# Two masked graph-attention layers with layer normalisation and residual additions

A Trainium2 kernel in raw Bass, and a series of changes to it. Each change is traced through the code, then its result is given.

The kernel keeps the 6144 × 128 node features in SBUF as 48 row tiles and runs two attention layers over them, with a middle block that projects the second layer's keys and values and fills `col_valid`. For each row tile of a layer the sync engine loads its adjacency rows, GpSimd fills `scores` with the masked value, VectorE writes the unmasked scores and normalises them, ScalarE takes the exponential and copies the transposes out of PSUM, and PE transposes the weights and accumulates 48 matmuls into `out_ps`. A row's 6144 columns are handled as 12 chunks of 512, with `sc_ps`, `tp_ps` and `p_t` double-buffered. Semaphores that rise per row or per chunk order the engines, and `Chain` makes VectorE wait on its own previous instruction.

## The reference

~~~python
import numpy as np
import jax
import jax.numpy as jnp
def _softmax(x, axis=-1):
    return jax.nn.softmax(x, axis=axis)
def _gelu(x):
    return jax.nn.gelu(x, approximate=True)
def _silu(x):
    return jax.nn.silu(x)
def _sigmoid(x):
    return jax.nn.sigmoid(x)
def _layernorm(x, axis=-1, eps=1e-05):
    m = jnp.mean(x, axis=axis, keepdims=True)
    v = jnp.var(x, axis=axis, keepdims=True)
    return (x - m) / jnp.sqrt(v + eps)
def _scatter_add(tgt, idx, src, axis=0):
    return tgt.at[idx].add(src)
def _segment_sum(src, seg, n):
    return jax.ops.segment_sum(src, seg, n)
kernel_name = 'mk_adj_preln_d2_adj_r2_2c888b'
def setup_inputs(seed: int=0):
    np.random.seed(seed)
    _w = jnp.asarray
    def _rec_inputs():
        import jax
        import jax.numpy as jnp
        _gk = jax.random.key(seed)
        x = -0.001003 + 1 * jax.random.normal(jax.random.fold_in(_gk, 1), (6144, 128), jnp.float32)
        _a = jax.random.bernoulli(jax.random.fold_in(_gk, 2), 0.000325521, (6144, 6144))
        adj = _a.astype(jnp.int32)
        return (x, adj)
    x, adj = _rec_inputs()
    def _L0_gnn_setup():
        import jax, jax.numpy as jnp
        import numpy as np
        M = 6144
        N = 6144
        D = 128
        TEMPERATURE = 0.07
        NEG_PAD = jnp.float32(-2 ** 32 + 1)
        key = jax.random.key(seed)
        k1, k2, k3, k4 = jax.random.split(key, 4)
        xx_anchor = jax.random.normal(k1, (M, D), dtype=jnp.float32)
        inp = jax.random.normal(k2, (N, D), dtype=jnp.float32)
        adj = (jax.random.uniform(k3, (M, N)) < 0.002).astype(jnp.int32)
        limit = jnp.sqrt(6.0 / (D + D)).astype(jnp.float32)
        weight = jax.random.uniform(k4, (D, D), minval=-limit, maxval=limit, dtype=jnp.float32)
        return {'xx_anchor': xx_anchor, 'input': inp, 'adj': adj, 'weight': weight}
    _L0_gnn_all = _L0_gnn_setup()
    _L0_gnn_in = {k: v for k, v in _L0_gnn_all.items() if k in ('input', 'weight')}
    del _L0_gnn_all
    def _L1_gnn_setup():
        import jax, jax.numpy as jnp
        import numpy as np
        N = 4096
        IN = 128
        OUT = 128
        THR = 0.0001
        ALPHA = 0.2
        NEG = -1000000000.0
        key = jax.random.key(seed)
        k1, k2, k3, k4 = jax.random.split(key, 4)
        inp = jax.random.normal(k1, (N, IN), jnp.float32)
        W = jax.random.normal(k2, (IN, OUT), jnp.float32) * (1.414 * np.sqrt(2.0 / (IN + OUT)))
        a = jax.random.normal(k3, (2 * OUT, 1), jnp.float32) * (1.414 * np.sqrt(2.0 / (2 * OUT + 1)))
        adj = jax.random.randint(k4, (N, N), 0, 2, jnp.int32)
        return {'input': inp, 'W': W, 'a': a, 'adj': adj, 'M': N}
    _L1_gnn_all = _L1_gnn_setup()
    _L1_gnn_in = {k: v for k, v in _L1_gnn_all.items() if k in ('W', 'a')}
    del _L1_gnn_all
    return {'x': x, 'adj': adj, 'L0_gnn_input': _L0_gnn_in['input'], 'L0_gnn_weight': _L0_gnn_in['weight'], 'L1_gnn_W': _L1_gnn_in['W'], 'L1_gnn_a': _L1_gnn_in['a']}
def reference(x, adj, L0_gnn_input, L0_gnn_weight, L1_gnn_W, L1_gnn_a):
    import jax
    import jax.numpy as jnp
    def _L0_gnn_ref(xx_anchor, input, adj, weight):
        import jax, jax.numpy as jnp
        import numpy as np
        M = 6144
        N = 6144
        D = 128
        TEMPERATURE = 0.07
        NEG_PAD = jnp.float32(-2 ** 32 + 1)
        anchor_adj = jnp.einsum('md,de,ne->mn', xx_anchor, weight, input)
        scores = jnp.where(adj > 0, anchor_adj, NEG_PAD)
        atten = jax.nn.softmax(scores / TEMPERATURE, axis=1)
        return atten @ input
    def _L1_gnn_ref(input, W, a, adj, M):
        import jax, jax.numpy as jnp
        import numpy as np
        N = 4096
        IN = 128
        OUT = 128
        THR = 0.0001
        ALPHA = 0.2
        NEG = -1000000000.0
        h = input @ W
        a_src = a[:OUT, 0]
        a_dst = a[OUT:, 0]
        e = jax.nn.leaky_relu((h[:M] @ a_src)[:, None] + (h @ a_dst)[None, :], negative_slope=ALPHA)
        valid = (adj[:M] > 0) & (h.sum(axis=1) != 0)[None, :]
        att = jax.nn.softmax(jnp.where(valid, e, NEG), axis=1)
        att = jnp.where(valid, att, 0.0)
        L = valid.sum(axis=1).astype(h.dtype)
        top = att.max(axis=1)
        attention = jnp.where(att >= THR, att, 0.0) * L[:, None]
        attention = jnp.where((top > THR)[:, None], attention, 0.0)
        h_prime = attention @ h
        return jax.nn.elu(h[:M] + h_prime)
    h = jnp.maximum(_layernorm(x, axis=-1), 0.0)
    x = x + _L0_gnn_ref(h, L0_gnn_input, adj, L0_gnn_weight)
    h = jnp.maximum(_layernorm(x, axis=-1), 0.0)
    x = x + _L1_gnn_ref(h, L1_gnn_W, L1_gnn_a, adj, 6144)
    return x
_drawn_inputs = setup_inputs
def setup_inputs(seed=0):
    import zlib
    import numpy as np
    out = dict(_drawn_inputs(seed))
    spreads = {}
    factors = {}
    for name, (base, spread) in spreads.items():
        noise = np.random.default_rng([zlib.crc32(name.encode()), seed]).standard_normal(out[name].shape)
        drawn = base * np.exp(spread * noise) if base else spread * noise
        out[name] = jnp.asarray(drawn.astype(out[name].dtype))
    for name, factor in factors.items():
        out[name] = (out[name] * factor).astype(out[name].dtype)
    return out
~~~

## The kernel

This version passes the check below.

~~~python
import concourse.bass as bass
from concourse import mybir
from contextlib import ExitStack
F32 = mybir.dt.float32
I32 = mybir.dt.int32
U8 = mybir.dt.uint8
ALU = mybir.AluOpType
ACT = mybir.ActivationFunctionType
AX = mybir.AxisListType.X
P = 128
EPS = 1e-5
TEMPERATURE = 0.07
NEG_PAD = float(-2 ** 32 + 1)
NEG = -1000000000.0
THR = 0.0001
ALPHA = 0.2
RSQRT_SEED = float(0x5F3759DF)
class Chain:
    def __init__(self, eng, sem):
        self.eng, self.sem, self.n = eng, sem, 0
    def __call__(self, ins):
        self.n += 1
        ins.then_inc(self.sem, 1)
        self.eng.wait_ge(self.sem, self.n)
    def step(self):
        self.n += 1
        self.eng.sem_inc(self.sem, 1)
        self.eng.wait_ge(self.sem, self.n)
    def reset(self):
        self.eng.sem_clear(self.sem)
        self.n = 0
def rsqrt(nc, link, y, var, tmp, half):
    link(nc.vector.tensor_scalar(half, var, 0.5, None, ALU.mult))
    link(nc.vector.tensor_scalar(y.bitcast(I32), var.bitcast(I32), -0.5, RSQRT_SEED, ALU.mult, ALU.add))
    for _ in range(4):
        link(nc.vector.tensor_tensor(tmp, y, y, ALU.mult))
        link(nc.vector.tensor_tensor(tmp, tmp, half, ALU.mult))
        link(nc.vector.tensor_scalar(tmp, tmp, -1.0, 1.5, ALU.mult, ALU.add))
        link(nc.vector.tensor_tensor(y, y, tmp, ALU.mult))
def dense_path(nc, x, adj, inp, w0, w1, a, out):
    N, D = x.shape
    T = N // P
    C = 512
    NC = N // C
    Q = C // P
    x_v = x.rearrange("(t p) d -> p t d", p=P)
    inp_v = inp.rearrange("(t p) d -> p t d", p=P)
    out_v = out.rearrange("(t p) d -> p t d", p=P)
    a_v = a.rearrange("(k d) o -> d (k o)", k=2)
    with ExitStack() as ctx:
        def sb(name, shape, dt=F32):
            return ctx.enter_context(nc.sbuf_tensor("d_" + name, shape, dt))
        def sem(name):
            return ctx.enter_context(nc.semaphore("d_" + name))
        x_all = sb("x_all", [P, T, D])
        key_in = sb("key_in", [P, D])
        values = sb("values", [P, T, D])
        keys_t = sb("keys_t", [P, N])
        col_valid = sb("col_valid", [P, N], U8)
        adj_sb = sb("adj", [P, N], I32)
        mask = sb("mask", [P, N], U8)
        scores = sb("scores", [P, N])
        w_sb = sb("w", [P, 2, D])
        a_sb = sb("a", [P, 2])
        a_dst_b = sb("a_dst_b", [P, P])
        ones = sb("ones", [P, P])
        ident = sb("ident", [P, P])
        zero_c = sb("zero_c", [P, 1])
        stats = sb("stats", [P, 6])
        mv = sb("mv", [P, 2])
        rstd = sb("rstd", [P, 1])
        nt1 = sb("nt1", [P, 1])
        nt2 = sb("nt2", [P, 1])
        shift = sb("shift", [P, 1])
        hid = sb("hid", [P, D])
        hid_t = sb("hid_t", [P, P])
        proj_t = sb("proj_t", [P, P])
        src_all = sb("src_all", [P, T])
        dst_c = sb("dst_c", [P, P])
        leak = sb("leak", [P, 2, C])
        row_max = sb("row_max", [P, 1])
        row_sum = sb("row_sum", [P, 1])
        recip = sb("recip", [P, 1])
        top = sb("top", [P, 1])
        n_valid = sb("n_valid", [P, 1])
        factor = sb("factor", [P, 1])
        z = sb("z", [P, D])
        zneg = sb("zneg", [P, D])
        p_t = sb("p_t", [P, 2, C])
        def pb(name):
            return ctx.enter_context(nc.psum_tensor("d_" + name, [P, C], F32))
        sc_ps = [pb("sc0"), pb("sc1")]
        tp_ps = [pb("tp0"), pb("tp1")]
        out_ps = pb("out_ps")
        sm_ps = pb("sm_ps")
        loaded, chain = sem("loaded"), sem("chain")
        ident_z, ident_r, ones_r = sem("ident_z"), sem("ident_r"), sem("ones_r")
        bcast_r = sem("bcast_r")
        with nc.Block() as block:
            @block.sync
            def _(sp):
                sp.dma_start(x_all[:], x_v).then_inc(loaded, 16)
                sp.dma_start(values[:], inp_v).then_inc(loaded, 16)
                sp.dma_start(w_sb[:, 0, :], w0).then_inc(loaded, 16)
                sp.dma_start(w_sb[:, 1, :], w1).then_inc(loaded, 16)
                sp.dma_start(a_sb[:], a_v, allow_slow_non_contiguous=True).then_inc(loaded, 16)
                sp.wait_ge(loaded, 80)
            @block.gpsimd
            def _(pool):
                pool.memset(ident[:], 0.0).then_inc(ident_z, 1)
                pool.memset(ones[:], 1.0).then_inc(ones_r, 1)
                pool.memset(zero_c[:], 0.0)
                pool.wait_ge(ident_z, 1)
                pool.affine_select(out=ident[:], in_=ident[:], compare_op=ALU.not_equal, fill=1.0, base=0,
                                   pattern=[[-1, P]], channel_multiplier=1).then_inc(ident_r, 1)
            @block.vector
            def _(dve):
                dve.wait_ge(loaded, 80)
                dve.wait_ge(ones_r, 1)
                nc.vector.tensor_scalar(a_dst_b[:], ones[:], a_sb[:, 1:2], None, ALU.mult).then_inc(bcast_r, 1)
        def layer_norm_relu(link, xt):
            link(nc.vector.bn_stats(stats[:], xt))
            link(nc.vector.bn_aggr(mv[:], stats[:]))
            link(nc.vector.tensor_scalar(mv[:, 1:2], mv[:, 1:2], EPS, None, ALU.add))
            rsqrt(nc, link, rstd[:], mv[:, 1:2], nt1[:], nt2[:])
            link(nc.vector.tensor_scalar(hid[:], xt, mv[:, 0:1], rstd[:], ALU.subtract, ALU.mult))
            return nc.vector.tensor_scalar(hid[:], hid[:], 0.0, None, ALU.max)
        with nc.Block() as block:
            key_loaded, key_turned, key_kept = sem("key_loaded"), sem("key_turned"), sem("key_kept")
            @block.sync
            def _(sp):
                with sp.Fori(0, T) as t:
                    sp.wait_ge(key_turned, t)
                    sp.dma_start(key_in[:], inp_v[:, t, :]).then_inc(key_loaded, 16)
            @block.tensor
            def _(pe):
                pe.wait_ge(ident_r, 1)
                with pe.Fori(0, T) as t:
                    pe.wait_ge(key_loaded, t * 16 + 16)
                    pe.wait_ge(key_kept, t)
                    nc.tensor.transpose(tp_ps[0][:, 0:P], key_in[:], ident[:]).then_inc(key_turned, 1)
            @block.scalar
            def _(act):
                with act.Fori(0, T) as t:
                    act.wait_ge(key_turned, t + 1)
                    nc.scalar.copy(keys_t[:, bass.ds(t * P, P)], tp_ps[0][:, 0:P]).then_inc(key_kept, 1)
        def attention(layer):
            def lsem(name):
                return sem(f"{name}{layer}")
            adj_loaded, adj_used = lsem("adj_loaded"), lsem("adj_used")
            hid_r, hid_turned, hid_kept = lsem("hid_r"), lsem("hid_turned"), lsem("hid_kept")
            proj_r, proj_kept = lsem("proj_r"), lsem("proj_kept")
            score_r, score_used = lsem("score_r"), lsem("score_used")
            filled, centred, exp_r, weights_r = lsem("filled"), lsem("centred"), lsem("exp_r"), lsem("weights_r")
            turned, turned_kept, mixed = lsem("turned"), lsem("turned_kept"), lsem("mixed")
            pool_step = lsem("pool_step")
            z_r, e_r, row_done = lsem("z_r"), lsem("e_r"), lsem("row_done")
            with nc.Block() as block:
                @block.sync
                def _(sp):
                    with sp.Fori(0, T) as t:
                        sp.wait_ge(adj_used, t)
                        sp.dma_start(adj_sb[:], adj[bass.ds(t * P, P), :]).then_inc(adj_loaded, 16)
                @block.gpsimd
                def _(pool):
                    with pool.Fori(0, T) as t:
                        pool.wait_ge(mixed, t)
                        pool.sem_inc(pool_step, 1)
                        pool.wait_ge(pool_step, 1)
                        pool.memset(scores[:], NEG if layer else NEG_PAD).then_inc(filled, 1)
                        pool.sem_clear(pool_step)
                @block.vector
                def _(dve):
                    link = Chain(dve, chain)
                    with dve.Fori(0, T) as t:
                        xt = x_all[:, t, :]
                        if layer == 0:
                            layer_norm_relu(link, xt).then_inc(hid_r, 1)
                        dve.wait_ge(adj_loaded, t * 16 + 16)
                        if layer == 0:
                            link(nc.vector.tensor_scalar(mask[:], adj_sb[:], 0.0, None, ALU.is_gt))
                        else:
                            link(nc.vector.scalar_tensor_tensor(mask[:], adj_sb[:], 0.0, col_valid[:],
                                                                ALU.is_gt, ALU.mult, accum_out=n_valid[:]))
                        dve.sem_inc(adj_used, 1)
                        dve.wait_ge(filled, t + 1)
                        for c in range(NC):
                            cs = slice(c * C, (c + 1) * C)
                            if layer == 0:
                                dve.wait_ge(score_r, t * NC + (c + 1))
                                link.step()
                                s_new = sc_ps[c % 2][:]
                            else:
                                s_new = leak[:, c % 2, :]
                                link(nc.vector.tensor_scalar(s_new, keys_t[:, cs], src_now[:], None, ALU.add)
                                     if c else nc.vector.tensor_copy(src_now[:], src_all[:, bass.ds(t, 1)]))
                                if c == 0:
                                    link(nc.vector.tensor_scalar(s_new, keys_t[:, cs], src_now[:], None, ALU.add))
                                link(nc.vector.scalar_tensor_tensor(s_new, s_new, ALPHA, s_new, ALU.mult, ALU.max))
                            last = nc.vector.copy_predicated(scores[:, cs], mask[:, cs], s_new)
                            if layer == 0:
                                last.then_inc(score_used, 1)
                        if layer == 0:
                            dve.wait_ge(score_used, t * NC + NC)
                        else:
                            link(last)
                        link(nc.vector.reduce_max(row_max[:], scores[:], AX))
                        nc.vector.tensor_scalar(scores[:], scores[:], row_max[:], None,
                                                ALU.subtract).then_inc(centred, 1)
                        dve.wait_ge(exp_r, t + 1)
                        last = nc.vector.reciprocal(recip[:], row_sum[:])
                        link(last)
                        if layer:
                            link(nc.vector.tensor_scalar(scores[:], scores[:], recip[:], None, ALU.mult))
                            link(nc.vector.tensor_tensor(scores[:], scores[:], mask[:], ALU.mult))
                            link(nc.vector.reduce_max(top[:], scores[:], AX))
                            link(nc.vector.scalar_tensor_tensor(factor[:], top[:], THR, n_valid[:], ALU.is_gt, ALU.mult))
                            link(nc.vector.scalar_tensor_tensor(scores[:], scores[:], THR, scores[:],
                                                                ALU.is_ge, ALU.mult))
                            dve.sem_inc(weights_r, 1)
                        dve.wait_ge(mixed, t + 1)
                        if layer == 0:
                            link(nc.vector.scalar_tensor_tensor(xt, out_ps[:, 0:D], recip[:], xt, ALU.mult, ALU.add))
                        else:
                            link(nc.vector.scalar_tensor_tensor(z[:], out_ps[:, 0:D], factor[:], values[:, t, :],
                                                                ALU.mult, ALU.add))
                            nc.vector.tensor_scalar(zneg[:], z[:], 0.0, None, ALU.min).then_inc(z_r, 1)
                            link(nc.vector.tensor_scalar(z[:], z[:], 0.0, -1.0, ALU.max, ALU.add))
                            dve.wait_ge(e_r, t + 1)
                            link(nc.vector.tensor_tensor(z[:], z[:], zneg[:], ALU.add))
                            link(nc.vector.tensor_tensor(xt, xt, z[:], ALU.add))
                        dve.sem_inc(row_done, 1)
                        link.reset()
                @block.scalar
                def _(act):
                    with act.Fori(0, T) as t:
                        if layer == 0:
                            act.wait_ge(hid_turned, t + 1)
                            nc.scalar.copy(hid_t[:], sm_ps[:, 0:P]).then_inc(hid_kept, 1)
                            act.wait_ge(proj_r, t + 1)
                            nc.scalar.copy(proj_t[:], sm_ps[:, P:2 * P]).then_inc(proj_kept, 1)
                        act.wait_ge(centred, t + 1)
                        nc.scalar.activation(scores[:], scores[:], ACT.Exp, bias=zero_c[:],
                                             scale=1.0 if layer else 1.0 / TEMPERATURE,
                                             accum_out=row_sum[:]).then_inc(exp_r, 1)
                        for c in range(NC):
                            act.wait_ge(turned, t * NC + (c + 1))
                            nc.scalar.copy(p_t[:, c % 2, :], tp_ps[c % 2][:]).then_inc(turned_kept, 1)
                        if layer:
                            act.wait_ge(z_r, t + 1)
                            nc.scalar.activation(zneg[:], zneg[:], ACT.Exp, bias=zero_c[:], scale=1.0).then_inc(e_r, 1)
                @block.tensor
                def _(pe):
                    def mix(c):
                        for q in range(Q):
                            k = c * Q + q
                            last = nc.tensor.matmul(out_ps[:, 0:D], p_t[:, c % 2, q * P:(q + 1) * P], values[:, k, :],
                                                    start=(k == 0), stop=(k == T - 1))
                        return last
                    with pe.Fori(0, T) as t:
                        if layer == 0:
                            pe.wait_ge(hid_r, t + 1)
                            nc.tensor.transpose(sm_ps[:, 0:P], hid[:], ident[:]).then_inc(hid_turned, 1)
                            pe.wait_ge(hid_kept, t + 1)
                            nc.tensor.matmul(sm_ps[:, P:2 * P], w_sb[:, 0, :], hid_t[:],
                                             start=True, stop=True).then_inc(proj_r, 1)
                            pe.wait_ge(proj_kept, t + 1)
                            for c in range(NC):
                                if c >= 2:
                                    pe.wait_ge(score_used, t * NC + (c - 1))
                                nc.tensor.matmul(sc_ps[c % 2][:], proj_t[:], keys_t[:, c * C:(c + 1) * C],
                                                 start=True, stop=True).then_inc(score_r, 1)
                            pe.wait_ge(exp_r, t + 1)
                        else:
                            pe.wait_ge(weights_r, t + 1)
                        pe.wait_ge(row_done, t)
                        for c in range(NC):
                            if c >= 2:
                                pe.wait_ge(turned_kept, t * NC + (c - 1))
                            for q in range(Q):
                                k = c * Q + q
                                last = nc.tensor.transpose(tp_ps[c % 2][:, q * P:(q + 1) * P],
                                                           scores[:, k * P:(k + 1) * P], ident[:])
                            last.then_inc(turned, 1)
                            if c:
                                pe.wait_ge(turned_kept, t * NC + c)
                                mix(c - 1).then_inc(mixed_part, 1)
                        pe.wait_ge(turned_kept, t * NC + NC)
                        mix(NC - 1).then_inc(mixed, 1)
        mixed_part = sem("mixed_part")
        src_now = sb("src_now", [P, 1])
        attention(0)
        hid_r, hid_turned, hid_kept = sem("hid_r"), sem("hid_turned"), sem("hid_kept")
        both_r, both_kept, parts_r, parts_kept = sem("both_r"), sem("both_kept"), sem("parts_r"), sem("parts_kept")
        valid_kept = sem("valid_kept")
        with nc.Block() as block:
            @block.vector
            def _(dve):
                link = Chain(dve, chain)
                with dve.Fori(0, T) as t:
                    layer_norm_relu(link, x_all[:, t, :]).then_inc(hid_r, 1)
                    dve.wait_ge(parts_r, t + 1)
                    link(nc.vector.tensor_scalar(col_valid[:, bass.ds(t * P, P)], out_ps[:, 0:P], 0.0, None,
                                                 ALU.not_equal))
                    dve.sem_inc(valid_kept, 1)
                    link.reset()
            @block.tensor
            def _(pe):
                pe.wait_ge(bcast_r, 1)
                with pe.Fori(0, T) as t:
                    pe.wait_ge(hid_r, t + 1)
                    nc.tensor.transpose(tp_ps[0][:, 0:P], hid[:], ident[:]).then_inc(hid_turned, 1)
                    pe.wait_ge(hid_kept, t + 1)
                    nc.tensor.matmul(tp_ps[1][:, 0:P], hid_t[:], w_sb[:, 1, :], start=True, stop=True)
                    nc.tensor.matmul(tp_ps[1][:, P:2 * P], w_sb[:, 1, :], hid_t[:], start=True,
                                     stop=True).then_inc(both_r, 1)
                    pe.wait_ge(both_kept, 2 * t + 2)
                    pe.wait_ge(valid_kept, t)
                    nc.tensor.matmul(sm_ps[:, 0:P], a_dst_b[:], proj_t[:], start=True, stop=True)
                    nc.tensor.matmul(out_ps[:, 0:P], ones[:], proj_t[:], start=True, stop=True)
                    nc.tensor.matmul(sm_ps[:, 2 * P:2 * P + 1], proj_t[:], a_sb[:, 0:1], start=True,
                                     stop=True).then_inc(parts_r, 1)
            @block.scalar
            def _(act):
                with act.Fori(0, T) as t:
                    act.wait_ge(hid_turned, t + 1)
                    nc.scalar.copy(hid_t[:], tp_ps[0][:, 0:P]).then_inc(hid_kept, 1)
                    act.wait_ge(both_r, t + 1)
                    nc.scalar.copy(values[:, t, :], tp_ps[1][:, 0:P]).then_inc(both_kept, 1)
                    nc.scalar.copy(proj_t[:], tp_ps[1][:, P:2 * P]).then_inc(both_kept, 1)
                    act.wait_ge(parts_r, t + 1)
                    nc.scalar.copy(keys_t[:, bass.ds(t * P, P)], sm_ps[:, 0:P]).then_inc(parts_kept, 1)
                    nc.scalar.copy(src_all[:, bass.ds(t, 1)], sm_ps[:, 2 * P:2 * P + 1]).then_inc(parts_kept, 1)
                    act.wait_ge(parts_kept, 2 * t + 2)
        attention(1)
        stored = sem("stored")
        with nc.Block() as block:
            @block.sync
            def _(sp):
                sp.dma_start(out_v, x_all[:]).then_inc(stored, 16)
                sp.wait_ge(stored, 16)
INPUTS = ["x", "adj", "L0_gnn_input", "L0_gnn_weight", "L1_gnn_W", "L1_gnn_a"]
def kernel(**inputs):
    import numpy as np
    import concourse.bacc as bacc
    from concourse.bass_utils import run_bass_kernel_spmd
    nc = bacc.Bacc("TRN2", target_bir_lowering=False, num_devices=1)
    arrays, args = {}, []
    for name in INPUTS:
        array = np.ascontiguousarray(inputs[name])
        arrays["in_" + name] = array
        args.append(nc.dram_tensor("in_" + name, array.shape, mybir.dt.from_np(array.dtype), kind="ExternalInput").ap())
    out = nc.dram_tensor("out_x", arrays["in_x"].shape, F32, kind="ExternalOutput").ap()
    dense_path(nc, *args, out)
    result = run_bass_kernel_spmd(nc, [arrays], core_ids=[0])
    return result.results[0]["out_x"]
~~~

## The check

Each version is built for the chip and then run in the instruction-level simulator with its race detector on. The run must end, and the outputs must be finite and agree with the reference within bounds. A version can fail by a data race (a PSUM bank conflict among them), a semaphore race, a deadlock, NaN or inf, wrong values, a read of memory that it has not written, or a refusal by the build. The simulator fills memory that was never written with NaN and refuses most reads of bytes that still belong to an earlier tile.

## Change 1, to the kernel above

~~~diff
--- before.py
+++ after.py
@@ -300,7 +300,7 @@
                 with dve.Fori(0, T) as t:
                     layer_norm_relu(link, x_all[:, t, :]).then_inc(hid_r, 1)
                     dve.wait_ge(parts_r, t + 1)
-                    link(nc.vector.tensor_scalar(col_valid[:, bass.ds(t * P, P)], out_ps[:, 0:P], 0.0, None,
+                    link(nc.vector.tensor_scalar(col_valid[:, bass.ds(t * P, P)], sm_ps[:, P:2 * P], 0.0, None,
                                                  ALU.not_equal))
                     dve.sem_inc(valid_kept, 1)
                     link.reset()
@@ -317,7 +317,7 @@
                     pe.wait_ge(both_kept, 2 * t + 2)
                     pe.wait_ge(valid_kept, t)
                     nc.tensor.matmul(sm_ps[:, 0:P], a_dst_b[:], proj_t[:], start=True, stop=True)
-                    nc.tensor.matmul(out_ps[:, 0:P], ones[:], proj_t[:], start=True, stop=True)
+                    nc.tensor.matmul(sm_ps[:, P:2 * P], ones[:], proj_t[:], start=True, stop=True)
                     nc.tensor.matmul(sm_ps[:, 2 * P:2 * P + 1], proj_t[:], a_sb[:, 0:1], start=True,
                                      stop=True).then_inc(parts_r, 1)
             @block.scalar
~~~

The change moves the `ones` matmul's product, and the `tensor_scalar` read that fills `col_valid`, from `out_ps` to columns P to 2P of `sm_ps`. Two things are to be checked: whether PE rewrites `sm_ps` only after `valid_kept` and `parts_kept` cover all reads of the previous pass, and whether VectorE's read and ScalarE's copies, all released by `parts_r`, are kept from accessing one PSUM bank together.

PE writes all three products of a trip into `sm_ps` and raises `parts_r` on the last. VectorE raises `valid_kept` after `link` has waited for its read, and PE waits `pe.wait_ge(valid_kept, t)`. ScalarE ends each trip with `act.wait_ge(parts_kept, 2 * t + 2)` and raises `both_kept` for the next trip only behind that wait, so PE's wait on `both_kept` covers ScalarE's two copies. Rewrites of `sm_ps` are ordered behind every earlier read.

`sm_ps` is 128 × 512 in fp32, 2048 bytes per partition, which is one bank. When `parts_r` reaches t + 1, ScalarE copies `sm_ps[:, 0:P]` into `keys_t` and VectorE reads `sm_ps[:, P:2 * P]`, each on all four quadrants. VectorE waits on no `parts_kept`, and ScalarE waits on no `valid_kept`, so nothing separates the two reads. Disjoint columns do not help: the Trainium skill's page "PSUM — Partial Sum Buffer" counts a ScalarE read beside a VectorE read in one bank and quadrant as a collision. The two reads race.

Verdict: it fails with a data race.

Result: the version failed with a data race.

~~~text
PsumBankConflict: PSUM bank conflict (core 0): DVE READ(d_sm_ps) and the earlier Activation READ(d_sm_ps) both use PSUM bank 5, partitions 0-31, and nothing orders them: the earlier instruction is Activation instruction #772 and engine DVE is only synchronized with Activation instructions through #771. Two engines may not access one 2048-byte PSUM bank within the same 32-partition quadrant at the same time, reads included and whether or not their bytes overlap (here partitions 0-127 on Activation and 0-127 on DVE): the bank is one single-ported RAM per partition and the hardware does not arbitrate. On trn2 the NEFF runs to completion and NRT reports TRAINIUM_NC_ERROR_TYPE_PSUM_COLLISION (NRT_EXEC_COMPLETED_WITH_ERR, code 1004), a colliding read can return corrupted data and a colliding Activation or DVE write is mostly dropped; measured for every pairing of a PE write, an Activation read or write and a DVE read or write in one block, clean across quadrants and across banks. Order the two with a semaphore wait, or put them on different banks. (neuron-cc's scheduler fences such pairs, in a pass concourse does not run; Tile serializes the accesses to each PSUM bank.)
[cut]
~~~

## Change 2, to the kernel above

~~~diff
--- before.py
+++ after.py
@@ -307,6 +307,7 @@
             @block.tensor
             def _(pe):
                 pe.wait_ge(bcast_r, 1)
+                pe.sem_inc(valid_kept, 1)
                 with pe.Fori(0, T) as t:
                     pe.wait_ge(hid_r, t + 1)
                     nc.tensor.transpose(tp_ps[0][:, 0:P], hid[:], ident[:]).then_inc(hid_turned, 1)
@@ -315,7 +316,7 @@
                     nc.tensor.matmul(tp_ps[1][:, P:2 * P], w_sb[:, 1, :], hid_t[:], start=True,
                                      stop=True).then_inc(both_r, 1)
                     pe.wait_ge(both_kept, 2 * t + 2)
-                    pe.wait_ge(valid_kept, t)
+                    pe.wait_ge(valid_kept, t + 1)
                     nc.tensor.matmul(sm_ps[:, 0:P], a_dst_b[:], proj_t[:], start=True, stop=True)
                     nc.tensor.matmul(out_ps[:, 0:P], ones[:], proj_t[:], start=True, stop=True)
                     nc.tensor.matmul(sm_ps[:, 2 * P:2 * P + 1], proj_t[:], a_sb[:, 0:1], start=True,
~~~

The change has the tensor engine increment `valid_kept` once before its loop and raises its wait on that semaphore from `t` to `t + 1`. Two things are to be checked: whether `valid_kept` at `t + 1` still implies that VectorE has finished `t` reads of `out_ps`, and whether increments of `valid_kept` from two engines leave every wait on it with a determined meaning.

VectorE raises `valid_kept` once per trip, after `link` has waited for its `tensor_scalar` read of `out_ps[:, 0:P]` to complete. PE contributes exactly one increment, placed before its loop. When PE passes `pe.wait_ge(valid_kept, t + 1)`, at most one of the t + 1 counts is its own, so at least t come from VectorE. The matmul into `out_ps` in trip t therefore still follows t finished reads.

The only wait on `valid_kept` is this one in PE, and no line clears the semaphore. In trip 0 it needs 1. VectorE cannot supply that count, because its first increment lies behind `dve.wait_ge(parts_r, t + 1)`, and `parts_r` rises only on a matmul after PE's wait. PE's own increment stands earlier in its program, so trip 0 proceeds. From then on each trip adds one VectorE count: trip 47 needs 48, which is PE's 1 plus 47 reads, and the final value is 49. The meaning of every wait is fixed, and none waits on a count that cannot arrive.

Verdict: it passes the check.

Result: the version passed the check.

## Change 3, on top of change 2

~~~diff
--- before.py
+++ after.py
@@ -129,15 +129,17 @@
             key_loaded, key_turned, key_kept = sem("key_loaded"), sem("key_turned"), sem("key_kept")
             @block.sync
             def _(sp):
+                sp.sem_inc(key_turned, 1)
                 with sp.Fori(0, T) as t:
-                    sp.wait_ge(key_turned, t)
+                    sp.wait_ge(key_turned, t + 1)
                     sp.dma_start(key_in[:], inp_v[:, t, :]).then_inc(key_loaded, 16)
             @block.tensor
             def _(pe):
                 pe.wait_ge(ident_r, 1)
+                pe.sem_inc(key_kept, 1)
                 with pe.Fori(0, T) as t:
                     pe.wait_ge(key_loaded, t * 16 + 16)
-                    pe.wait_ge(key_kept, t)
+                    pe.wait_ge(key_kept, t + 1)
                     nc.tensor.transpose(tp_ps[0][:, 0:P], key_in[:], ident[:]).then_inc(key_turned, 1)
             @block.scalar
             def _(act):
@@ -158,13 +160,15 @@
             with nc.Block() as block:
                 @block.sync
                 def _(sp):
+                    sp.sem_inc(adj_used, 1)
                     with sp.Fori(0, T) as t:
-                        sp.wait_ge(adj_used, t)
+                        sp.wait_ge(adj_used, t + 1)
                         sp.dma_start(adj_sb[:], adj[bass.ds(t * P, P), :]).then_inc(adj_loaded, 16)
                 @block.gpsimd
                 def _(pool):
+                    pool.sem_inc(mixed, 1)
                     with pool.Fori(0, T) as t:
-                        pool.wait_ge(mixed, t)
+                        pool.wait_ge(mixed, t + 1)
                         pool.sem_inc(pool_step, 1)
                         pool.wait_ge(pool_step, 1)
                         pool.memset(scores[:], NEG if layer else NEG_PAD).then_inc(filled, 1)
@@ -218,7 +222,7 @@
                             link(nc.vector.scalar_tensor_tensor(scores[:], scores[:], THR, scores[:],
                                                                 ALU.is_ge, ALU.mult))
                             dve.sem_inc(weights_r, 1)
-                        dve.wait_ge(mixed, t + 1)
+                        dve.wait_ge(mixed, t + 2)
                         if layer == 0:
                             link(nc.vector.scalar_tensor_tensor(xt, out_ps[:, 0:D], recip[:], xt, ALU.mult, ALU.add))
                         else:
@@ -257,6 +261,7 @@
                             last = nc.tensor.matmul(out_ps[:, 0:D], p_t[:, c % 2, q * P:(q + 1) * P], values[:, k, :],
                                                     start=(k == 0), stop=(k == T - 1))
                         return last
+                    pe.sem_inc(row_done, 1)
                     with pe.Fori(0, T) as t:
                         if layer == 0:
                             pe.wait_ge(hid_r, t + 1)
@@ -273,7 +278,7 @@
                             pe.wait_ge(exp_r, t + 1)
                         else:
                             pe.wait_ge(weights_r, t + 1)
-                        pe.wait_ge(row_done, t)
+                        pe.wait_ge(row_done, t + 1)
                         for c in range(NC):
                             if c >= 2:
                                 pe.wait_ge(turned_kept, t * NC + (c - 1))
~~~

The change adds one initial increment to `key_turned`, `key_kept`, `adj_used`, `mixed` and `row_done`, and raises several of the waits on them by one. Two things are to be checked: whether VectorE's wait for `mixed` at `t + 2` passes only after row `t`'s last matmul into `out_ps`, and whether ScalarE's wait for `key_turned` at `t + 1` passes only after transpose `t` into `tp_ps[0]`.

`mixed` receives one increment from GpSimd before its loop and one from PE per row, on `mix(NC - 1)`. VectorE's wait at t + 2 thus needs t + 1 from PE, so row t's last matmul into `out_ps` is complete. GpSimd's own wait at t + 1 needs t finished rows. This place holds.

`key_turned` receives one increment from `sp.sem_inc(key_turned, 1)` and one from PE per transpose. ScalarE's wait is still `act.wait_ge(key_turned, t + 1)`, which t transposes now satisfy. In trip 0 the sync engine's increment alone brings the count to 1, before the first `key_in` DMA is issued. PE's transpose 0 has to wait for that DMA through `key_loaded` at 16, and the Trainium skill's page "DMA: Bandwidth & Descriptors" gives a DMA about 2 µs of fixed cost.

ScalarE has nothing else to wait for, so it copies `tp_ps[0][:, 0:P]` at once. Transpose 0 is the first instruction of the whole kernel that writes `tp_ps[0]`, so the copy reads PSUM that was never written.

Verdict: it reads memory that it has not written, or goes out of bounds.

Result: the version read memory that it had not written, or went out of bounds.

~~~text
RuntimeError: Attempt to read data for psum tensor d_tp0 (id: 3) accessed memory that's uninitialized
~~~

## Change 4, on top of change 2

~~~diff
--- before.py
+++ after.py
@@ -129,20 +129,22 @@
             key_loaded, key_turned, key_kept = sem("key_loaded"), sem("key_turned"), sem("key_kept")
             @block.sync
             def _(sp):
+                sp.sem_inc(key_turned, 1)
                 with sp.Fori(0, T) as t:
-                    sp.wait_ge(key_turned, t)
+                    sp.wait_ge(key_turned, t + 1)
                     sp.dma_start(key_in[:], inp_v[:, t, :]).then_inc(key_loaded, 16)
             @block.tensor
             def _(pe):
                 pe.wait_ge(ident_r, 1)
+                pe.sem_inc(key_kept, 1)
                 with pe.Fori(0, T) as t:
                     pe.wait_ge(key_loaded, t * 16 + 16)
-                    pe.wait_ge(key_kept, t)
+                    pe.wait_ge(key_kept, t + 1)
                     nc.tensor.transpose(tp_ps[0][:, 0:P], key_in[:], ident[:]).then_inc(key_turned, 1)
             @block.scalar
             def _(act):
                 with act.Fori(0, T) as t:
-                    act.wait_ge(key_turned, t + 1)
+                    act.wait_ge(key_turned, t + 2)
                     nc.scalar.copy(keys_t[:, bass.ds(t * P, P)], tp_ps[0][:, 0:P]).then_inc(key_kept, 1)
         def attention(layer):
             def lsem(name):
@@ -158,13 +160,15 @@
             with nc.Block() as block:
                 @block.sync
                 def _(sp):
+                    sp.sem_inc(adj_used, 1)
                     with sp.Fori(0, T) as t:
-                        sp.wait_ge(adj_used, t)
+                        sp.wait_ge(adj_used, t + 1)
                         sp.dma_start(adj_sb[:], adj[bass.ds(t * P, P), :]).then_inc(adj_loaded, 16)
                 @block.gpsimd
                 def _(pool):
+                    pool.sem_inc(mixed, 1)
                     with pool.Fori(0, T) as t:
-                        pool.wait_ge(mixed, t)
+                        pool.wait_ge(mixed, t + 1)
                         pool.sem_inc(pool_step, 1)
                         pool.wait_ge(pool_step, 1)
                         pool.memset(scores[:], NEG if layer else NEG_PAD).then_inc(filled, 1)
@@ -218,7 +222,7 @@
                             link(nc.vector.scalar_tensor_tensor(scores[:], scores[:], THR, scores[:],
                                                                 ALU.is_ge, ALU.mult))
                             dve.sem_inc(weights_r, 1)
-                        dve.wait_ge(mixed, t + 1)
+                        dve.wait_ge(mixed, t + 2)
                         if layer == 0:
                             link(nc.vector.scalar_tensor_tensor(xt, out_ps[:, 0:D], recip[:], xt, ALU.mult, ALU.add))
                         else:
@@ -257,6 +261,7 @@
                             last = nc.tensor.matmul(out_ps[:, 0:D], p_t[:, c % 2, q * P:(q + 1) * P], values[:, k, :],
                                                     start=(k == 0), stop=(k == T - 1))
                         return last
+                    pe.sem_inc(row_done, 1)
                     with pe.Fori(0, T) as t:
                         if layer == 0:
                             pe.wait_ge(hid_r, t + 1)
@@ -273,7 +278,7 @@
                             pe.wait_ge(exp_r, t + 1)
                         else:
                             pe.wait_ge(weights_r, t + 1)
-                        pe.wait_ge(row_done, t)
+                        pe.wait_ge(row_done, t + 1)
                         for c in range(NC):
                             if c >= 2:
                                 pe.wait_ge(turned_kept, t * NC + (c - 1))
~~~

The change adds one initial increment to `key_turned`, `key_kept`, `adj_used`, `mixed` and `row_done`, and raises waits on them by one. Two things are to be checked: whether ScalarE's wait for `key_turned` at `t + 2` passes exactly when transpose `t` into `tp_ps[0]` is complete, and whether every wait on `mixed`, which GpSimd and PE both increment, counts the initial increment.

`key_turned` gets one count from the sync engine and one per transpose from PE. ScalarE's wait at t + 2 therefore needs t + 1 transposes, the last of which is transpose t. The sync engine's wait at t + 1 needs t transposes, so `key_in` is reloaded only after it was read. `key_kept` has one count from PE itself, so its wait at t + 1 needs t copies out of `tp_ps[0]`. In trip 0 the sync engine and PE each supply the count they need, so neither blocks.

`mixed` is waited on in two lines. GpSimd's `pool.wait_ge(mixed, t + 1)` stands for t finished rows and VectorE's `dve.wait_ge(mixed, t + 2)` for t + 1; both include GpSimd's one early count. The last VectorE wait, at t = 47, needs 49, which is 1 + 48.

`adj_used` and `row_done` each have one waiter, which also adds the early count: t + 1 there stands for t VectorE increments. Each layer creates its own semaphores, so both layers start these counts at zero.

Verdict: it passes the check.

Result: the version passed the check.

## Change 5, on top of change 4

~~~diff
--- before.py
+++ after.py
@@ -222,7 +222,7 @@
                             link(nc.vector.scalar_tensor_tensor(scores[:], scores[:], THR, scores[:],
                                                                 ALU.is_ge, ALU.mult))
                             dve.sem_inc(weights_r, 1)
-                        dve.wait_ge(mixed, t + 2)
+                        dve.wait_ge(mixed, t + 1)
                         if layer == 0:
                             link(nc.vector.scalar_tensor_tensor(xt, out_ps[:, 0:D], recip[:], xt, ALU.mult, ALU.add))
                         else:
~~~

The change lowers VectorE's wait on `mixed` from `t + 2` to `t + 1`, leaving GpSimd's initial increment of that semaphore in place. Two things are to be checked: whether VectorE reads `out_ps` only after row `t`'s last matmul into it has completed, and whether the `row_done` increment that follows lets PE start row `t + 1`'s matmuls into `out_ps` only after that read.

`mixed` holds one count from GpSimd's increment before its loop and one per row from PE's `mix(NC - 1)`. At t + 1 VectorE's wait needs only t finished rows. It even adds nothing: VectorE has already waited for `filled` at t + 1, whose memset follows GpSimd's own wait for `mixed` at t + 1. In layer 0, row 0, the value 1 comes from GpSimd alone.

Once `exp_r` reaches 1, VectorE runs one `reciprocal` on a 128 × 1 column and then reads `out_ps[:, 0:D]`. PE starts from the same `exp_r`, but before its first matmul into `out_ps` it has eight transposes to issue and must wait for ScalarE's copy of a 512-column chunk through `turned_kept`. No earlier line of the kernel writes `out_ps`, so VectorE reads PSUM that was never written.

`row_done` rises after that linked read, and PE's wait at t + 1 includes PE's own early count, so row t + 1's matmuls do follow VectorE's read in row t. That order does not place the read behind row t's own 48 matmuls.

Verdict: it reads memory that it has not written, or goes out of bounds.

Result: the version read memory that it had not written, or went out of bounds.

~~~text
RuntimeError: Attempt to read data for psum tensor d_out_ps (id: 5) accessed memory that's uninitialized
~~~
